# A change to a kernel

A Trainium2 kernel in Tile for eight cores. Each change is traced through the code before it is run; then its result is given, and at the end why.

## The inputs

From the reference program:

~~~python
kernel_name = 'mk_macaron_d1_jaxref_r8_86ccf9'
~~~

The reference program's inputs, by name, type and shape, before any split over the cores:

~~~text
L0_attn_hidden_states: bfloat16 [8, 256, 256]
L0_attn_Wq: bfloat16 [256, 256]
L0_attn_Wk: bfloat16 [256, 64]
L0_attn_Wv: bfloat16 [256, 64]
L0_attn_Wo: bfloat16 [256, 256]
L0_ffn_W_fc: bfloat16 [1024, 256]
L0_ffn_W_proj: bfloat16 [256, 1024]
~~~

## The kernel

This version passes the check below.

~~~python
import numpy as np
from contextlib import ExitStack
import ml_dtypes
from concourse import bass, mybir
from concourse.masks import make_identity
from concourse.replica_groups import PhysicalAddress, get_dma_mask_from_physical, logical_to_physical_core_id
BF = mybir.dt.bfloat16
F32 = mybir.dt.float32
ALU = mybir.AluOpType
ACTF = mybir.ActivationFunctionType
AX = mybir.AxisListType.X
ALL8 = ("core_a", "core_b", "hbm")
GROUPS = [list(range(8))]
EPS32 = float(np.finfo(np.float32).eps)
def input_shard_spec():
    return {
        "L0_attn_hidden_states": (ALL8, None, None),
        "L0_ffn_W_fc": (ALL8, None),
        "L0_ffn_W_proj": (None, ALL8),
    }
def rope_tables():
    freq = 1.0 / 10000.0 ** (np.arange(0, 8, 2, dtype=np.float32) / 8)
    ang = np.arange(256, dtype=np.float32)[None, :] * freq[:, None]
    cos, sin = np.cos(ang), np.sin(ang)
    tab = np.zeros((4, 32, 3, 256), np.float32)
    for e in range(8):
        c, s = cos[e // 2], sin[e // 2] * (1 if e % 2 else -1)
        tab[:, e, 0], tab[:, 16 + e, 0] = c, c
        tab[:, e, 1], tab[:, 16 + e, 1] = s, s
        tab[:, e, 2], tab[:, 16 + e, 2] = c, s
    tab[:, 8:16, 0] = 1.0
    tab[:, 8:16, 2] = 1.0
    return tab.reshape(128, 768).astype(ml_dtypes.bfloat16)
def kernel(tc, ins, outs):
    nc = tc.nc
    V, S, P, T = nc.vector, nc.scalar, nc.gpsimd, nc.tensor
    E = mybir.EngineType
    x_d, out = ins["L0_attn_hidden_states"], outs[0]
    table = nc.inline_tensor(rope_tables(), name="rope")
    with ExitStack() as es:
        one = es.enter_context(tc.sbuf_pool(name="one", bufs=1))
        psum = es.enter_context(tc.psum_pool(name="psum", bufs=2))
        def ps(tag, shape, dt=F32):
            return psum.tile(shape, dt, name=tag, tag=tag, bufs=dict(sc=4, mm=2, y=2)[tag])
        def sb(shape, dt, name):
            return one.tile(shape, dt, name=name)
        wfc = sb([128, 256], BF, "wfc")
        wpj = sb([128, 2, 128], BF, "wpj")
        x_in = sb([128, 2, 256], BF, "x_in")
        wq = sb([128, 2, 256], BF, "wq")
        wk = sb([128, 2, 64], BF, "wk")
        wv = sb([128, 2, 64], BF, "wv")
        wo = sb([128, 2, 256], BF, "wo")
        tab = sb([128, 3, 256], BF, "tab")
        cp = lambda ap: ap.rearrange("(c p) n -> p c n", p=128)
        nc.sync.dma_start(out=wfc[:], in_=ins["L0_ffn_W_fc"][:, :])
        nc.scalar.dma_start(out=wpj[:], in_=cp(ins["L0_ffn_W_proj"]))
        nc.sync.dma_start(out=x_in[:], in_=cp(x_d[0]))
        nc.sync.dma_start(out=wq[:], in_=cp(ins["L0_attn_Wq"]))
        nc.sync.dma_start(out=wk[:], in_=cp(ins["L0_attn_Wk"]))
        for c in range(2):
            nc.sync.dma_start(out=wo[:, c, :], in_=ins["L0_attn_Wo"].rearrange("(b c e) n -> c b e n", c=2, e=16)[c])
        nc.sync.dma_start(out=tab[:], in_=table[:, :].rearrange("p (k s) -> p k s", k=3))
        nc.sync.dma_start(out=wv[:], in_=cp(ins["L0_attn_Wv"]))
        es.enter_context(tc.manual_schedule(engines={E.PE, E.DVE, E.Activation, E.Pool}))
        S.preload_act_table_set("natural_log_exp_and_others")
        zero = sb([128, 512], BF, "zero")
        V.memset(zero[:], 0.0)
        cst = sb([128, 3], F32, "cst")
        V.memset(cst[:, 0:1], 4.0 * EPS32)
        V.memset(cst[:, 1:2], 1e-5)
        V.memset(cst[:, 2:3], -0.5)
        eps5 = cst[:, 1:2]
        def keep_warm(n):
            for _ in range(n):
                T.matmul(heat[:], lhsT=zero[:, 0:128], rhs=zero[:], start=True, stop=True)
        ident = sb([128, 128], BF, "ident")
        make_identity(nc, ident[:])
        ones = sb([128, 128], BF, "ones")
        mean1 = sb([128, 128], BF, "mean1")
        nsq = sb([128, 128], BF, "nsq")
        V.memset(ones[:], 1.0)
        V.memset(mean1[:], 1.0 / 256)
        V.memset(nsq[:], -1.0 / 128)
        wqx = sb([128, 2, 4, 4, 32], BF, "wqx")
        wkx = sb([128, 2, 2, 4, 32], BF, "wkx")
        wvc = sb([128, 2, 64], BF, "wvc")
        vaug = sb([128, 2, 4, 17], BF, "vaug")
        P.memset(wqx[:], 0.0)
        P.memset(wkx[:], 0.0)
        P.memset(vaug[:], 1.0)
        kz = sb([128, 4, 2, 128], BF, "kz")
        P.memset(kz[:], 0.0)
        ev1 = sb([128, 8, 2, 128], BF, "ev1")
        ev2 = sb([128, 8, 256], BF, "ev2")
        w1l = sb([128, 2, 128], BF, "w1l")
        w2l = sb([128, 256], BF, "w2l")
        def mm(shape, dt=F32):
            return ps("mm", shape, dt)
        def transpose2(dst, src, eng, w=128):
            tp = mm([128, 2, w], BF)
            for c in range(2):
                T.transpose(tp[:, c, :], src(c), ident[0:w, 0:w])
            (S.copy if eng is S else V.tensor_copy)(dst, tp[:])
        class Tern:
            def __init__(self, w3, name):
                self.w3 = w3
                self.sg, self.ab, self.sw, self.m = (sb([128, 64, 4], BF, f"{n}_{name}") for n in ("sg", "ab", "sw", "m"))
                self.q = sb([128, 256], BF, f"q_{name}")
                self.count = 64
                self.tot = sb([128, 4], F32, f"tot_{name}")
                self.sc = sb([128, 4], BF, f"sc_{name}")
                self.scb = self.sc[:].unsqueeze(1).to_broadcast([128, 64, 4])
            def act(self):
                S.activation(self.sg[:].rearrange("p e g -> p g e"), self.w3, ACTF.Sign)
                S.activation(self.ab[:].rearrange("p e g -> p g e"), self.w3, ACTF.Abs, scale=2.0)
            def total(self):
                V.tensor_reduce(self.tot[:], self.w3, axis=AX, op=ALU.add, apply_absolute_value=True)
            def act_sum(self):
                S.activation(self.sg[:].rearrange("p e g -> p g e"), self.w3, ACTF.Sign)
                for g in range(4):
                    S.activation(self.ab[:, :, g], self.w3[:, g, :], ACTF.Abs, scale=2.0, accum_out=self.tot[:, g:g + 1])
                self.count = 128
            def scale(self):
                V.tensor_scalar(self.sc[:], self.tot[:], 1.0 / self.count, 1e-8, op0=ALU.mult, op1=ALU.max)
            def signed(self):
                V.tensor_tensor(self.sw[:], self.sg[:], self.scb, op=ALU.mult)
            def mask(self):
                V.tensor_tensor(self.m[:], self.ab[:], self.scb, op=ALU.is_gt)
            def final(self, c):
                gs = slice(2 * c, 2 * c + 2)
                V.tensor_tensor(self.part(c).rearrange("p (g e) -> p e g", g=2), self.m[:, :, gs], self.sw[:, :, gs], op=ALU.mult)
            def part(self, c):
                return self.q[:, c * 128:(c + 1) * 128]
        fc = Tern(wfc[:].rearrange("p (g e) -> p g e", g=4), "fc")
        pj = Tern(wpj[:].rearrange("p c (g e) -> p (c g) e", g=2), "pj")
        xcT = sb([128, 2, 2, 128], BF, "xcT")
        xc = sb([128, 2, 256], BF, "xc")
        dg = sb([128, 2, 128], BF, "dg")
        class Ln1:
            def __init__(self, ck):
                self.ck = ck
                self.st, self.mv = sb([128, 6], F32, f"st_{ck}"), sb([128, 2], F32, f"mv_{ck}")
            def stats(self):
                V.bn_stats(self.st[:], x_in[:, self.ck, :])
            def aggr(self):
                V.bn_aggr(self.mv[:], self.st[:])
            def center(self):
                V.tensor_scalar(xc[:, self.ck, :], x_in[:, self.ck, :], self.mv[:, 0:1], None, op0=ALU.subtract)
            def floor(self):
                ve, c4 = sb([128, 1], F32, f"ve_{self.ck}"), sb([128, 1], F32, f"c4_{self.ck}")
                P.tensor_scalar(ve[:], self.mv[:, 1:2], 1e-5, None, op0=ALU.add)
                P.tensor_tensor(c4[:], ve[:], ve[:], op=ALU.mult)
                P.tensor_scalar(dg[:, self.ck, :], ident[:], c4[:], 1024 * EPS32, op0=ALU.mult, op1=ALU.mult)
            def transp(self, eng):
                transpose2(xcT[:, self.ck, :, :], lambda c: xc[:, self.ck, c * 128:(c + 1) * 128], eng)
        ln = [Ln1(0), Ln1(1)]
        cm = sb([128, 384], BF, "cm")
        def col_means():
            cps = mm([128, 384])
            for w_, o_, n_ in ((wq, 0, 256), (wk, 256, 64), (wv, 320, 64)):
                for c in range(2):
                    T.matmul(cps[:, o_:o_ + n_], lhsT=mean1[:], rhs=w_[:, c, :], start=c == 0, stop=c == 1)
            S.copy(cm[:], cps[:])
        cmq = cm[:, 0:256].rearrange("p (g j e) -> p j g e", g=4, j=4)
        cmk = cm[:, 256:320].rearrange("p (g e) -> p g e", g=4)
        def less(eng, dst, src, m):
            eng.tensor_tensor(dst, src, m, op=ALU.subtract)
        def prep_k():
            for c in range(2):
                srk = wk[:, c, :].rearrange("p (g e) -> p g e", g=4)
                dst = wkx[:, :, c, :, :]
                less(P, dst[:, 0, :, 0:16], srk, cmk)
                less(P, dst[:, 0, :, 16:24], srk[:, :, 0:8], cmk[:, :, 0:8])
                for par in range(2):
                    twice = lambda ap: ap[:, :, 1 - par:8:2].unsqueeze(2).to_broadcast([128, 4, 2, 4])
                    less(P, dst[:, 1, :, :].rearrange("p g (k e) -> p g k e", k=2)[:, :, :, par:8:2], twice(srk), twice(cmk))
        def prep_q(c):
            src = wq[:, c, :].rearrange("p (g j e) -> p j g e", g=4, j=4)
            less(V, wqx[:, c, :, :, 0:16], src, cmq)
            for par in range(2):
                less(P, wqx[:, c, :, :, 16 + par:24:2], src[:, :, :, 1 - par:8:2], cmq[:, :, :, 1 - par:8:2])
        def prep_v(c):
            less(V, wvc[:, c, :], wv[:, c, :], cm[:, 320:384])
        woc = sb([128, 2, 256], BF, "woc")
        wos = sb([128, 2], F32, "wos")
        def prep_o():
            V.tensor_reduce(wos[:], wo[:], axis=AX, op=ALU.add)
            V.tensor_scalar(wos[:], wos[:], 1.0 / 256, None, op0=ALU.mult)
            for c in range(2):
                V.tensor_scalar(woc[:, c, :], wo[:, c, :], wos[:, c:c + 1], None, op0=ALU.subtract)
        class Ffn:
            def __init__(self, xT, w, name):
                self.xT, self.w, self.name = xT, w, name
                self.r1, self.h, self.hh = (sb([128, 8, w], BF, f"{n}_{name}") for n in ("r1", "h", "hh"))
                self.z = {}
                self.vc = sb([w, 1], F32, f"ve_{name}"), sb([w, 1], F32, f"c4_{name}")
                self.lf = sb([w, 1], F32, f"fl_{name}"), sb([w, 1], F32, f"f_{name}")
                self.y = None
                self.x2q = sb([128, 2, w], BF, f"x2q_{name}")
            def cols(self, k):
                return slice(0, self.w) if k is None else slice(64 * k, 64 * k + 64)
            def rows(self, half):
                return slice(0, 8) if half is None else slice(4 * half, 4 * half + 4)
            def up(self, half, tag="mm", k=None):
                cs, rs = self.cols(k), self.rows(half)
                z = self.z[half, k] = ps(tag, [128, rs.stop - rs.start, cs.stop - cs.start])
                for r in range(rs.start, rs.stop):
                    for c in range(2):
                        T.matmul(z[:, r - rs.start, :], lhsT=ev1[:, r, c, :], rhs=self.xT[:, c, cs], start=c == 0, stop=c == 1)
            def relu(self, half, eng, k=None):
                dst, src = self.r1[:, self.rows(half), self.cols(k)], self.z[half, k][:]
                if eng is S:
                    S.activation(dst, src, ACTF.Relu)
                else:
                    V.tensor_scalar(dst, src, 0.0, None, op0=ALU.max)
            def times_self(self, eng, dst, src, half, k):
                at = (slice(None), self.rows(half), self.cols(k))
                if eng is S:
                    S.activation(dst[at], src[at], ACTF.Square)
                else:
                    eng.tensor_tensor(dst[at], src[at], src[at], op=ALU.mult)
            def square(self, half, eng=None, k=None):
                self.times_self(eng or V, self.h, self.r1, half, k)
            def square2(self, half, eng=None, k=None):
                self.times_self(eng or V, self.hh, self.h, half, k)
            def down_t(self, half):
                if half == 0:
                    self.y = ps("y", [128, 2, self.w])
                    T.matmul(self.y[:], lhsT=zero[:, 0:128], rhs=zero[:, 0:2 * self.w], start=True, stop=False)
                for r in range(4 * half, 4 * half + 4):
                    for d in range(2):
                        T.matmul(self.y[:, d, :], lhsT=ev2[:, r, d * 128:(d + 1) * 128], rhs=self.h[:, r, :],
                                 start=False, stop=r == 7 and d == 1)
            def power_t(self, half, ck):
                if half == 0:
                    self.ms = ps("sc", [128, self.w])
                    T.matmul(self.ms[:], lhsT=ones[:], rhs=dg[:, ck, :], start=True, stop=False)
                for r in range(4 * half, 4 * half + 4):
                    T.matmul(self.ms[:], lhsT=ones[:], rhs=self.hh[:, r, :], start=False, stop=r == 7)
            def squares(self, k=None, eng=P):
                cs = self.cols(k)
                eng.tensor_tensor(self.x2q[:, :, cs], self.xT[:, :, cs], self.xT[:, :, cs], op=ALU.mult)
            def variance(self):
                self.vg = ps("sc", [self.w, 2])
                for c in range(2):
                    T.matmul(self.vg[:, 1:2], lhsT=self.x2q[:, c, :], rhs=mean1[:, 0:1], start=c == 0, stop=c == 1)
            def power(self, half):
                for r in range(4 * half, 4 * half + 4):
                    T.matmul(self.vg[:, 0:1], lhsT=self.hh[:, r, :], rhs=ones[:, 0:1], start=r == 0, stop=r == 7)
            def down(self, half, tag="y"):
                if self.y is None:
                    self.y = ps(tag, [self.w, 256])
                for r in range(4 * half, 4 * half + 4):
                    T.matmul(self.y[:], lhsT=self.h[:, r, :], rhs=ev2[:, r, :], start=r == 0, stop=r == 7)
            def floor(self):
                ve, self.c4 = self.vc
                V.tensor_scalar(ve[:], self.vg[:, 1:2], 1e-5, None, op0=ALU.add)
                V.scalar_tensor_tensor(self.c4[:], ve[:], 4.0 * EPS32, ve[:], op0=ALU.mult, op1=ALU.mult)
            def factor(self):
                l, self.f = self.lf
                S.activation(l[:], self.vg[:, 0:1], ACTF.Ln, scale=4.0 / 1024, bias=self.c4[:])
                S.activation(self.f[:], l[:], ACTF.Exp, scale=-0.5)
            def add(self, dst, res):
                V.scalar_tensor_tensor(dst, self.y[:], self.f[:], res, op0=ALU.mult, op1=ALU.add)
        u1 = sb([128, 2, 2, 128], BF, "u1")
        x1T = sb([128, 2, 2, 128], BF, "x1T")
        xnT = sb([128, 2, 2, 128], BF, "xnT")
        x1c = sb([128, 2, 2, 128], BF, "x1c")
        qsb = sb([128, 4, 256], BF, "qsb")
        f1 = [Ffn(xcT[:, ck, :, :], 128, f"1{ck}") for ck in range(2)]
        rows = {}
        def row_ln(key, src, **kw):
            l = rows[key] = sb([128, 128], F32, f"rl_{key}")
            S.activation(l[:], src, ACTF.Ln, **kw)
        def row_exp(key):
            f = sb([128, 128], F32, f"rf_{key}")
            S.activation(f[:], rows[key][:], ACTF.Exp, scale=-0.5)
            rows[key] = f[:].unsqueeze(1).to_broadcast([128, 2, 128])
        def f_ln(ck):
            row_ln(f"f{ck}", f1[ck].ms[:], scale=4.0 / 1024)
        def f_exp(ck):
            row_exp(f"f{ck}")
        def half_ffn(ck):
            V.tensor_tensor(u1[:, ck, :, :], f1[ck].y[:], rows[f"f{ck}"], op=ALU.mult)
        def residual(ck):
            V.tensor_tensor(x1T[:, ck, :, :], u1[:, ck, :, :], xcT[:, ck, :, :], op=ALU.add)
        sq, m2 = (sb([128, 2, 2, 128], BF, "sq"), sb([128, 2, 128], BF, "m2"))
        mps, e2 = [None, None], [None, None]
        def mean(ck, tag):
            mps[ck] = ps(tag, [128, 128])
            for c in range(2):
                T.matmul(mps[ck][:], lhsT=mean1[:], rhs=u1[:, ck, c, :], start=c == 0, stop=c == 1)
        def sq_x(ck, eng):
            if eng is S:
                S.activation(sq[:, ck, :, :], x1T[:, ck, :, :], ACTF.Square)
            else:
                V.tensor_tensor(sq[:, ck, :, :], x1T[:, ck, :, :], x1T[:, ck, :, :], op=ALU.mult)
        def sq_mean(ck):
            S.activation(m2[:, ck, :], mps[ck][:], ACTF.Square)
        def var(ck, tag):
            e2[ck] = ps(tag, [128, 128])
            for c in range(2):
                T.matmul(e2[ck][:], lhsT=mean1[:], rhs=sq[:, ck, c, :], start=c == 0, stop=False)
            T.matmul(e2[ck][:], lhsT=nsq[:], rhs=m2[:, ck, :], start=False, stop=True)
        def n_ln(ck):
            row_ln(f"n{ck}", e2[ck][:], bias=eps5)
        def n_exp(ck):
            row_exp(f"n{ck}")
        def center_x(ck):
            V.tensor_tensor(x1c[:, ck, :, :], x1T[:, ck, :, :], mps[ck][:].unsqueeze(1).to_broadcast([128, 2, 128]), op=ALU.subtract)
        def norm_x(ck):
            P.tensor_tensor(xnT[:, ck, :, :], x1T[:, ck, :, :], rows[f"n{ck}"], op=ALU.mult)
        tabn = sb([128, 2, 3, 128], F32, "tabn")
        def table_k(ck):
            V.tensor_tensor(tabn[:, ck, 0:2, :], tab[:, 0:2, ck * 128:(ck + 1) * 128], rows[f"n{ck}"], op=ALU.mult)
        def table_q(ck):
            P.tensor_tensor(tabn[:, ck, 2, :], tab[:, 2, ck * 128:(ck + 1) * 128], rows[f"n{ck}"][:, 0, :], op=ALU.mult)
        x1t = sb([128, 2, 256], BF, "x1t")
        def residual_t(ck):
            xt = ps("y", [128, 256])
            T.matmul(xt[:], lhsT=ident[:], rhs=x_in[:, ck, :], start=True, stop=False)
            for c in range(2):
                T.matmul(xt[:, c * 128:(c + 1) * 128], lhsT=u1[:, ck, c, :], rhs=ident[:], start=False, stop=c == 1)
            S.copy(x1t[:, ck, :], xt[:])
        kps, qps, vps = [None, None], [None, None], [None, None]
        def proj_k(ck, tag):
            kps[ck] = ps(tag, [128, 2, 128])
            for ab in range(2):
                for c in range(2):
                    T.matmul(kps[ck][:, ab, :], lhsT=wkx[:, ab, c, :, :], rhs=x1T[:, ck, c, :], start=c == 0, stop=c == 1)
        def proj_q(ck, n, *tags):
            qps[ck] = []
            for j0 in range(0, 4, n):
                t = ps(tags[j0 // n], [128, n, 128])
                for j in range(n):
                    for c in range(2):
                        T.matmul(t[:, j, :], lhsT=wqx[:, c, j0 + j, :, :], rhs=x1T[:, ck, c, :], start=c == 0, stop=c == 1)
                qps[ck].append(t)
        def proj_v(ck, tag, eng):
            vps[ck] = ps(tag, [128, 64])
            for c in range(2):
                T.matmul(vps[ck][:], lhsT=xnT[:, ck, c, :], rhs=wvc[:, c, :], start=c == 0, stop=c == 1)
            (S.copy if eng is S else V.tensor_copy)(vaug[:, ck, :, 0:16], vps[ck][:].rearrange("p (g e) -> p g e", g=4))
        ktmp = sb([128, 2, 2, 128], BF, "ktmp")
        def rope_k(ck):
            V.tensor_tensor(ktmp[:, ck, :, :], kps[ck][:], tabn[:, ck, 0:2, :], op=ALU.mult)
        def add_k(ck, g, eng):
            row = slice(32 * g, 32 * g + 32)
            eng.tensor_tensor(kz[row, g, ck, :], ktmp[row, ck, 0, :], ktmp[row, ck, 1, :], op=ALU.add)
        def rope_q(ck, a=0, b=128):
            V.tensor_tensor(qsb[:, :, ck * 128 + a:ck * 128 + b], qps[ck][0][:, :, a:b], tabn[:, ck, 2:3, a:b].to_broadcast([128, 4, b - a]), op=ALU.mult)
        CH = [(64 * i, 64) for i in range(4)]
        pt = [sb([128, 2, 4, 4, w], BF, f"pt_{i}") for i, (_, w) in enumerate(CH)]
        def score(i, gs, ts):
            s0, w = CH[i]
            g, m, t0, n = gs.start, gs.stop - gs.start, ts.start, ts.stop - ts.start
            t = ps("sc", [128, n, m, 4, w])
            for b in range(m):
                for k in range(n):
                    T.matmul(t[:, k, b, :, :], lhsT=kz[:, g + b, t0 + k, :], rhs=qsb[:, :, s0:s0 + w], start=True, stop=True)
            S.activation(pt[i][:, ts, gs, :, :], t[:], ACTF.Exp, scale=0.25)
        o = [None] * 4
        every = [sb([128, 8, 256], BF, "every_0")] + [sb([64, 8, 256], BF, f"every_{i}") for i in (1, 2)]
        onT2, x2T2, x2, fin = ([sb(shape, dt, f"{n}_{f}") for f in range(2)] for n, shape, dt in (
            ("onT", [128, 2, 128], BF), ("x2T", [128, 2, 128], BF), ("x2", [128, 256], F32), ("fin", [128, 256], BF)))
        half_of = lambda t, i: t[s0_f(i)][:, :, CH[i][0] % 128:CH[i][0] % 128 + CH[i][1]]
        s0_f = lambda i: CH[i][0] // 128
        onT, x2T = [half_of(onT2, i) for i in range(4)], [half_of(x2T2, i) for i in range(4)]
        blank = sb([128, 512], BF, "blank")
        f2 = [Ffn(x2T2[f][:], 128, f"2{f}") for f in range(2)]
        def pv(i):
            o[i] = ps("y", [128, 8, 17])
            for g in range(4):
                for b in range(2):
                    for tch in range(2):
                        T.matmul(o[i][:, 2 * g + b, :], lhsT=pt[i][:, tch, g, 2 * b:2 * b + 2, :].rearrange("p c s -> p (c s)"), rhs=vaug[:, tch, g, :], start=tch == 0, stop=tch == 1)
        def inv_o(i):
            rec = sb([128, CH[i][1] // 8], F32, f"rec_{i}")
            V.reciprocal(rec[:], o[i][:, :, 16])
            return rec
        def norm_o(i, rec):
            n = CH[i][1] // 8
            on = sb([128, n, 16], BF, f"on_{i}")
            V.tensor_tensor(on[:], o[i][:, :, 0:16], rec[:].unsqueeze(2).to_broadcast([128, n, 16]), op=ALU.mult)
            return on[:].rearrange("p h e -> p (h e)")
        def turn_o(i, onf):
            tp = mm([128, 128], BF)
            T.transpose(tp[:], onf, ident[:])
            V.tensor_copy(onT[i], tp[:].rearrange("p (c s) -> p c s", c=2))
        def proj_t(i):
            s0, w = CH[i]
            xp = mm([128, 2, w])
            for d in range(2):
                for c in range(2):
                    T.matmul(xp[:, d, :], lhsT=woc[:, c, d * 128:(d + 1) * 128], rhs=onT[i][:, c, :], start=c == 0, stop=c == 1)
            V.tensor_tensor(x2T[i], xp[:], x1c[:, s0 // 128, :, s0 % 128:s0 % 128 + w], op=ALU.add)
        def proj(f, tag="y", eng=S):
            y2 = ps(tag, [128, 256])
            T.matmul(y2[:], lhsT=ident[:], rhs=x1t[:, f, :], start=True, stop=False)
            for c in range(2):
                T.matmul(y2[:], lhsT=onT2[f][:, c, :], rhs=wo[:, c, :], start=False, stop=c == 1)
            return lambda: (S.copy if eng is S else V.tensor_copy)(x2[f][:], y2[:])
        good = sb([128, 2, 32], BF, "good")
        NF = 16
        bad, mine, seen, flag = sb([NF, 64], BF, "bad"), sb([NF, 32], BF, "mine"), sb([NF, 8, 32], BF, "seen"), sb([1, 1], F32, "flag")
        V.memset(mine[:], 0.0)
        def inside(i, rec):
            n = CH[i][1] // 8
            cs = slice(n * i, n * i + n)
            P.tensor_scalar(good[:, 0, cs], rec[:], 1e-25, None, op0=ALU.is_gt)
            P.tensor_scalar(good[:, 1, cs], rec[:], 1e25, None, op0=ALU.is_lt)
        def count():
            tot = ps("mm", [NF, 64])
            T.matmul(tot[:], lhsT=ones[:, 0:NF], rhs=good[:].rearrange("p a n -> p (a n)"), start=True, stop=True)
            return tot
        def raise_flag(tot):
            V.tensor_scalar(bad[:], tot[:], 127.5, None, op0=ALU.is_lt, op1=ALU.add, accum_out=mine[:, 0:1])
        def any_flag():
            V.tensor_reduce(flag[:], seen[0:1, :, :], axis=mybir.AxisListType.XY, op=ALU.add)
        def load_flag():
            return nc.values_load(flag[:].bitcast(mybir.dt.int32), engines=[E.PE, E.DVE, E.Activation, E.Pool, E.SP], min_val=0, max_val=2 ** 31 - 1,
                                  skip_runtime_bounds_check_because="a count, as the bits of a float that is not negative")
        def exact():
            with tc.For_i(0, 4, 1) as g:
                one_g = bass.ds(g, 1)
                oes = ps("y", [128, 2, 4, 17])
                for ck in range(2):
                    for b in range(2):
                        sc = ps("sc", [128, 2, 256])
                        for c in range(2):
                            T.matmul(sc[:, c, :], lhsT=qsb[:, 2 * b + c, ck * 128:(ck + 1) * 128], rhs=kz[:, one_g, :, :].rearrange("p g t s -> p (g t s)"), start=True, stop=True)
                        top, pe, pT = ex_m[b], ex_p[b], ex_t[b]
                        V.tensor_reduce(top[:], sc[:], axis=AX, op=ALU.max)
                        V.tensor_scalar(top[:], top[:], -0.25, None, op0=ALU.mult)
                        tp = mm([128, 2, 2, 128], BF)
                        for c in range(2):
                            S.activation(pe[:, c, :], sc[:, c, :], ACTF.Exp, scale=0.25, bias=top[:, c:c + 1])
                            for t in range(2):
                                T.transpose(tp[:, c, t, :], pe[:, c, t * 128:(t + 1) * 128], ident[:])
                        V.tensor_copy(pT[:], tp[:])
                        for c in range(2):
                            for t in range(2):
                                T.matmul(oes[:, ck, 2 * c + b, :], lhsT=pT[:, c, t, :], rhs=vaug[:, t, one_g, :].rearrange("p g e -> p (g e)"), start=t == 0, stop=t == 1)
                    V.reciprocal(ex_r[:], oes[:, ck, :, 16])
                    V.tensor_tensor(ex_o[:, ck, :, one_g, :, :].rearrange("p c g b e -> p c (g b) e"), oes[:, ck, :, 0:16].rearrange("p (c b) e -> p c b e", c=2),
                                    ex_r[:].rearrange("p (c b) -> p c b", c=2).unsqueeze(3).to_broadcast([128, 2, 2, 16]), op=ALU.mult)
            for ck in range(2):
                transpose2(onT2[ck][:], lambda c: ex_o[:, ck, c, :, :, :].rearrange("p g b e -> p (g b e)"), V)
        ex_m, ex_r = [sb([128, 2], F32, f"ex_m{b}") for b in range(2)], sb([128, 4], F32, "ex_r")
        ex_o = sb([128, 2, 2, 4, 2, 16], BF, "ex_o")
        ex_p = [sb([128, 2, 256], BF, f"ex_p{b}") for b in range(2)]
        ex_t = [sb([128, 2, 2, 128], BF, f"ex_t{b}") for b in range(2)]
        with tc.collective(replica_groups=GROUPS, shared_outs=[ev1[:], ev2[:]], sems=2) as cc:
            a, b = cc.sems
            heat = ps("y", [128, 512])
            keep_warm(7)
            fc.act()
            fc.total()
            fc.scale()
            fc.signed()
            fc.mask()
            for c in range(2):
                fc.final(c)
            pj.act_sum()
            for c in range(2):
                tp = mm([128, 128], BF)
                T.transpose(tp[:], fc.part(c), ident[:])
                (S.copy, V.tensor_copy)[c](w1l[:, c, :], tp[:])
                if c == 0:
                    ln[0].stats()
            n1 = cc.remote_dma_broadcast_einops(ev1[:], w1l[:], remote_sem=a, repeat="R p c f -> S p R c f")
            pj.scale()
            ln[0].aggr()
            pj.signed()
            pj.mask()
            ln[0].center()
            for c in range(2):
                pj.final(c)
            keep_warm(2)
            col_means()
            ln[0].transp(S)
            ln[1].stats()
            transpose2(w2l[:].rearrange("p (c d) -> p c d", c=2), pj.part, S)
            ln[1].aggr()
            ln[1].center()
            n2 = cc.remote_dma_broadcast_einops(ev2[:], w2l[:], remote_sem=b, repeat="R p f -> S p R f")
            ln[0].floor()
            ln[1].transp(S)
            ln[1].floor()
            cc.wait_inc(a, n1, acquire=[ev1[:]])
            cc.wait_inc(b, n2, acquire=[ev2[:]])
        prep_k()
        for c in range(2):
            prep_q(c)
            prep_v(c)
        prep_o()
        for ck in range(2):
            for half in range(2):
                f1[ck].up(half, "sc")
        for ck in range(2):
            for half in range(2):
                f1[ck].relu(half, S)
        f1[0].square(0)
        f1[0].square(1)
        f1[0].square2(0)
        f1[0].square2(1)
        f1[0].down_t(0)
        f1[0].down_t(1)
        f1[0].power_t(0, 0)
        f1[0].power_t(1, 0)
        f_ln(0)
        f_exp(0)
        f1[1].square(0)
        f1[1].square(1)
        f1[1].square2(0)
        f1[1].square2(1)
        f1[1].down_t(0)
        f1[1].down_t(1)
        half_ffn(0)
        residual(0)
        sq_x(0, V)
        mean(0, "mm")
        sq_mean(0)
        f1[1].power_t(0, 1)
        f1[1].power_t(1, 1)
        f_ln(1)
        var(0, "mm")
        proj_k(0, "sc")
        proj_q(0, 4, "sc")
        center_x(0)
        n_ln(0)
        f_exp(1)
        n_exp(0)
        residual_t(0)
        half_ffn(1)
        residual(1)
        table_k(0)
        table_q(0)
        mean(1, "mm")
        sq_x(1, S)
        sq_mean(1)
        rope_k(0)
        residual_t(1)
        rope_q(0, 0, 64)
        var(1, "mm")
        add_k(0, 0, V)
        add_k(0, 1, V)
        add_k(0, 2, P)
        add_k(0, 3, P)
        norm_x(0)
        proj_k(1, "y")
        n_ln(1)
        n_exp(1)
        rope_q(0, 64, 128)
        table_k(1)
        rope_k(1)
        add_k(1, 0, V)
        add_k(1, 1, V)
        add_k(1, 2, P)
        add_k(1, 3, P)
        table_q(1)
        low, high, both = slice(0, 2), slice(2, 4), slice(0, 2)
        one_g = [slice(g, g + 1) for g in range(4)]
        recs, onf = [None] * 4, [None] * 4
        def finish(i):
            recs[i] = inv_o(i)
            onf[i] = norm_o(i, recs[i])
        for i in range(2):
            for gs in (low, high):
                score(i, gs, slice(0, 1))
        proj_q(1, 4, "y")
        rope_q(1)
        center_x(1)
        norm_x(1)
        proj_v(0, "mm", V)
        for gs in (low, high):
            score(0, gs, slice(1, 2))
        proj_v(1, "mm", V)
        for gs in (low, high):
            score(1, gs, slice(1, 2))
        score(2, one_g[0], both)
        V.memset(blank[:], 0.0)
        for e in every:
            n = e.shape[0]
            nc.sync.dma_start(out=e[:].rearrange("p (a b) f -> p a (b f)", b=2), in_=blank[0:n, :].unsqueeze(1).to_broadcast([n, 4, 512]))
        pv(0)
        finish(0)
        inside(0, recs[0])
        score(2, one_g[1], both)
        score(2, one_g[2], both)
        pv(1)
        recs[1] = inv_o(1)
        turn_o(0, onf[0])
        onf[1] = norm_o(1, recs[1])
        inside(1, recs[1])
        score(2, one_g[3], both)
        score(3, one_g[0], both)
        proj_t(0)
        f2[0].squares(0)
        turn_o(1, onf[1])
        score(3, one_g[1], both)
        proj_t(1)
        f2[0].squares(1)
        score(3, one_g[2], both)
        f2[0].up(None, "sc", 0)
        f2[0].relu(None, V, 0)
        score(3, one_g[3], both)
        pv(2)
        finish(2)
        f2[0].square(None, V, 0)
        f2[0].up(None, "sc", 1)
        f2[0].relu(None, S, 1)
        pv(3)
        recs[3] = inv_o(3)
        turn_o(2, onf[2])
        f2[0].square2(None, S, 0)
        evac0 = proj(0, "sc")
        onf[3] = norm_o(3, recs[3])
        inside(2, recs[2])
        inside(3, recs[3])
        f2[0].square(None, V, 1)
        proj_t(2)
        f2[1].squares(0)
        turn_o(3, onf[3])
        evac0()
        f2[0].variance()
        pieces = [(0, 0, 128), (1, 0, 64), (1, 64, 64)]
        def send(cc, i):
            f, p0, n = pieces[i]
            return cc.remote_dma_broadcast_einops(every[i][:], fin[f][p0:p0 + n, :], remote_sem=cc.sems[i], repeat="R p f -> S p R f")
        def route(arm, rank):
            first = arm.logical - arm.logical % 8
            phys = lambda r: logical_to_physical_core_id(first + r, arm.node_id_4, trn_type="TRN2")
            return PhysicalAddress.from_phys(phys(0)), get_dma_mask_from_physical(phys(rank), phys(0))
        def store(i):
            f, p0, n = pieces[i]
            nc.sync.dma_start(out=out[:, f * 128 + p0:f * 128 + p0 + n, :].rearrange("r p d -> p r d"), in_=every[i][:])
        with tc.collective(replica_groups=GROUPS, shared_outs=[e[:] for e in every] + [seen[:]], sems=4) as cc:
            f2[0].down(0)
            f2[0].floor()
            f2[0].square2(None, V, 1)
            proj_t(3)
            f2[1].squares(1)
            f2[1].up(None, "sc", 0)
            f2[1].relu(None, S, 0)
            tot = count()
            raise_flag(tot)
            nf = cc.remote_dma_broadcast_einops(seen[:], mine[:], remote_sem=cc.sems[3], repeat="R p f -> S p R f")
            f2[1].up(0, "sc", 1)
            f2[1].relu(0, S, 1)
            f2[1].up(1, "sc", 1)
            f2[1].relu(1, S, 1)
            f2[0].power(0)
            f2[0].power(1)
            f2[0].factor()
            f2[1].square(None, V, 0)
            f2[0].down(1)
            f2[1].square(0, V, 1)
            f2[1].square(1, V, 1)
            f2[1].square2(None, V, 0)
            f2[0].add(fin[0][:], x2[0][:])
            f2[1].variance()
            evac1 = proj(1, "mm")
            f2[1].square2(0, S, 1)
            f2[1].square2(1, S, 1)
            evac1()
            f2[1].floor()
            f2[1].down(0, "sc")
            f2[1].power(0)
            f2[1].power(1)
            f2[1].factor()
            f2[1].down(1)
            f2[1].add(fin[1][:], x2[1][:])
            for arm in tc.SwitchCoreId([E.Pool], n=256):
                rank = arm.logical % 8
                to, mask = route(arm, rank)
                for i, (f, p0, n) in enumerate(pieces):
                    cc.remote_dma(every[i][:, rank, :], fin[f][p0:p0 + n, :], remote_sem=cc.sems[i], pid=to.pnc, routing_id=to.rid, dma_engine_mask=mask)
                if rank == 0:
                    for i in range(3):
                        cc.wait_inc(cc.sems[i], sum(route(arm, r)[1].bit_count() for r in range(8)), acquire=[every[i][:]])
            cc.wait_inc(cc.sems[3], nf, acquire=[seen[:]])
        for i in range(3):
            store(i)
        any_flag()
        redo = load_flag()
        with tc.If(redo > 0):
            exact()
            for i in range(4):
                proj_t(i)
            for f in range(2):
                g = f2[f]
                g.y = None
                g.squares(None, V)
                for half in range(2):
                    g.up(half, "sc")
                    g.relu(half, S)
                    g.square(half)
                    g.square2(half)
                    g.down(half)
                g.variance()
                for half in range(2):
                    g.power(half)
                g.floor()
                g.factor()
                proj(f)()
                g.add(fin[f][:], x2[f][:])
            with tc.collective(replica_groups=GROUPS, shared_outs=[e[:] for e in every], sems=3) as cc:
                ns = [send(cc, i) for i in range(3)]
                for i in range(3):
                    cc.wait_inc(cc.sems[i], ns[i], acquire=[every[i][:]])
            for i in range(3):
                store(i)
~~~

## The check

Each version is built for the chip and then run in the instruction-level simulator with its race detector on. The run must end, and the outputs must be finite and agree with the reference within bounds. A version can fail by a data race, a semaphore race, a deadlock, NaN or inf, wrong values, a read of memory that it has not written, or a refusal by the build. The simulator fills memory that was never written with NaN and refuses most reads of bytes that still belong to an earlier tile. Tile gives a tile its slot at its first write; tiles of one tag take their slots in the order in which the code first writes them, while other ready work may be reordered; a deadlock over slots is found when the kernel is built.

## Change 1, to the kernel above

~~~diff
--- before.py
+++ after.py
@@ -311,11 +311,9 @@
             V.tensor_tensor(x1c[:, ck, :, :], x1T[:, ck, :, :], mps[ck][:].unsqueeze(1).to_broadcast([128, 2, 128]), op=ALU.subtract)
         def norm_x(ck):
             P.tensor_tensor(xnT[:, ck, :, :], x1T[:, ck, :, :], rows[f"n{ck}"], op=ALU.mult)
-        tabn = sb([128, 2, 3, 128], F32, "tabn")
-        def table_k(ck):
-            V.tensor_tensor(tabn[:, ck, 0:2, :], tab[:, 0:2, ck * 128:(ck + 1) * 128], rows[f"n{ck}"], op=ALU.mult)
-        def table_q(ck):
-            P.tensor_tensor(tabn[:, ck, 2, :], tab[:, 2, ck * 128:(ck + 1) * 128], rows[f"n{ck}"][:, 0, :], op=ALU.mult)
+        tabn = sb([128, 2, 1, 128], F32, "tabn")
+        def table_q(ck, eng):
+            eng.tensor_tensor(tabn[:, ck, 0, :], tab[:, 2, ck * 128:(ck + 1) * 128], rows[f"n{ck}"][:, 0, :], op=ALU.mult)
         x1t = sb([128, 2, 256], BF, "x1t")
         def residual_t(ck):
             xt = ps("y", [128, 256])
@@ -342,14 +340,15 @@
             for c in range(2):
                 T.matmul(vps[ck][:], lhsT=xnT[:, ck, c, :], rhs=wvc[:, c, :], start=c == 0, stop=c == 1)
             (S.copy if eng is S else V.tensor_copy)(vaug[:, ck, :, 0:16], vps[ck][:].rearrange("p (g e) -> p g e", g=4))
-        ktmp = sb([128, 2, 2, 128], BF, "ktmp")
+        ktmp, ksum = sb([128, 2, 2, 128], F32, "ktmp"), sb([128, 2, 128], F32, "ksum")
         def rope_k(ck):
-            V.tensor_tensor(ktmp[:, ck, :, :], kps[ck][:], tabn[:, ck, 0:2, :], op=ALU.mult)
-        def add_k(ck, g, eng):
+            V.tensor_tensor(ktmp[:, ck, :, :], kps[ck][:], tab[:, 0:2, ck * 128:(ck + 1) * 128], op=ALU.mult)
+            V.tensor_tensor(ksum[:, ck, :], ktmp[:, ck, 0, :], ktmp[:, ck, 1, :], op=ALU.add)
+        def norm_k(ck, g, eng):
             row = slice(32 * g, 32 * g + 32)
-            eng.tensor_tensor(kz[row, g, ck, :], ktmp[row, ck, 0, :], ktmp[row, ck, 1, :], op=ALU.add)
+            eng.tensor_tensor(kz[row, g, ck, :], ksum[row, ck, :], rows[f"n{ck}"][row, 0, :], op=ALU.mult)
         def rope_q(ck, a=0, b=128):
-            V.tensor_tensor(qsb[:, :, ck * 128 + a:ck * 128 + b], qps[ck][0][:, :, a:b], tabn[:, ck, 2:3, a:b].to_broadcast([128, 4, b - a]), op=ALU.mult)
+            V.tensor_tensor(qsb[:, :, ck * 128 + a:ck * 128 + b], qps[ck][0][:, :, a:b], tabn[:, ck, :, a:b].to_broadcast([128, 4, b - a]), op=ALU.mult)
         CH = [(64 * i, 64) for i in range(4)]
         pt = [sb([128, 2, 4, 4, w], BF, f"pt_{i}") for i, (_, w) in enumerate(CH)]
         def score(i, gs, ts):
@@ -529,37 +528,35 @@
         proj_k(0, "sc")
         proj_q(0, 4, "sc")
         center_x(0)
+        rope_k(0)
         n_ln(0)
         f_exp(1)
         n_exp(0)
         residual_t(0)
         half_ffn(1)
+        table_q(0, V)
+        norm_k(0, 2, P)
+        norm_k(0, 3, P)
+        norm_k(0, 0, V)
+        norm_k(0, 1, V)
+        rope_q(0, 0, 64)
         residual(1)
-        table_k(0)
-        table_q(0)
         mean(1, "mm")
         sq_x(1, S)
         sq_mean(1)
-        rope_k(0)
         residual_t(1)
-        rope_q(0, 0, 64)
+        rope_q(0, 64, 128)
+        proj_k(1, "y")
+        norm_x(0)
         var(1, "mm")
-        add_k(0, 0, V)
-        add_k(0, 1, V)
-        add_k(0, 2, P)
-        add_k(0, 3, P)
-        norm_x(0)
-        proj_k(1, "y")
+        rope_k(1)
         n_ln(1)
         n_exp(1)
-        rope_q(0, 64, 128)
-        table_k(1)
-        rope_k(1)
-        add_k(1, 0, V)
-        add_k(1, 1, V)
-        add_k(1, 2, P)
-        add_k(1, 3, P)
-        table_q(1)
+        norm_k(1, 0, V)
+        norm_k(1, 1, V)
+        norm_k(1, 2, P)
+        norm_k(1, 3, P)
+        table_q(1, P)
         low, high, both = slice(0, 2), slice(2, 4), slice(0, 2)
         one_g = [slice(g, g + 1) for g in range(4)]
         recs, onf = [None] * 4, [None] * 4
~~~

### Trace

**Step 1. The hunks.**
- Hunk 1: `tabn` shrinks from `[128, 2, 3, 128]` to `[128, 2, 1, 128]` F32. `table_k` goes. `table_q` takes an engine and writes index 0.
- Hunk 2: `ktmp` becomes F32 and `ksum` `[128, 2, 128]` F32 is new. `rope_k` multiplies `kps` by raw `tab`, then adds into `ksum`. `norm_k` replaces `add_k` and writes `kz[row, g, ck, :]`. `rope_q` reads `tabn[:, ck, :, a:b]`.
- Hunk 3: the call order between `center_x(0)` and the scores changes. It touches PSUM tags "sc", "mm" and "y" and the queues of PE, DVE, Activation and Pool. No semaphore, collective or DMA line changes.

**Step 2. Names and space.** Does anything still call `table_k` or `add_k`, or index `tabn` at 2? The old calls all sit in the removed lines of hunk 3, and `exact()` uses only `qsb`, `kz` and `vaug`. The only reader of `tabn` is `rope_q`, which now takes the whole length-1 dimension.

Bytes per partition: `tabn` goes from 3072 to 1024, `ktmp` from 1024 to 2048, and `ksum` adds 1024. The sum is 4096 before and 4096 after, so space is unchanged.

**Step 3. Shapes and operands.**
- `table_q`: the output is `[128, 128]`, `tab[:, 2, ck * 128:...]` is `[128, 128]`, and `rows[...][:, 0, :]` is `[128, 128]` from the broadcast view `[128, 2, 128]`. All are SBUF, so Pool for ck=1 is legal.
- `rope_k`, first line: `kps[ck][:]` is `[128, 2, 128]` in PSUM, and `tab[:, 0:2, ...]` is `[128, 2, 128]` in SBUF. The Trainium skill's PSUM page allows a VectorE instruction one PSUM tensor input, and here there is one. The second line is SBUF only.
- `norm_k`: for g=3, `row` is 96:128. `kz[row, 3, ck, :]`, `ksum[row, ck, :]` and `rows[...][row, 0, :]` are each `[32, 128]`. Pool handles g=2 and 3 and touches no PSUM.
- `rope_q`: `tabn[:, ck, :, a:b]` is `[128, 1, 64]`, broadcast to `[128, 4, 64]`, matching `qps[ck][0][:, :, a:b]`. For ck=1 the width is 128.

The VectorE page warns about two SBUF inputs starting in different quadrants. For `norm_k` on DVE, g=0 starts both inputs at partition 0 and g=1 starts both at 32, so neither instruction is of that kind. The Pool ones start both inputs at 64 or 96.

**Step 4. Is the arithmetic the same?** Before: kz = k_a·(cos·n) + k_b·(sin·n). After: kz = (k_a·cos + k_b·sin)·n. The factor n depends on the column (token) only, and `row_exp` gives it on every partition because `mean1` and `nsq` as lhsT spread the mean over 128 rows. The same factor therefore comes out of the bracket.

Which rows of kz are filled? Rows 32g to 32g+31 of slice g, as before. The other rows keep the zeros of `P.memset(kz[:], 0.0)`. Rows 24 to 31 of each block have `tab` zero at indices 0 and 1, and `ktmp` there is a finite product with zero. Intermediates are now F32, so rounding shrinks if anything.

**Step 5. Who writes each operand before its first read?** `manual_schedule` names PE, DVE, Activation and Pool, so code order is taken as queue order on those engines.
- `rope_k(0)` reads `kps[0]`, written by `proj_k(0, "sc")` three calls earlier, and `tab`, filled by the early sync DMA.
- `table_q(0, V)` and `norm_k(0, ...)` read `rows["n0"]`. Is it still the Ln tile at that point? `n_exp(0)` is called before `residual_t(0)`, and `row_exp` replaces the entry with the exp view, so `[:, 0, :]` has its three dimensions.
- `rope_q(0, 0, 64)` follows `table_q(0, V)` on the same queue. Tile puts the wait between them.
- `rope_k(1)` follows `proj_k(1, "y")`, which reads `x1T[:, 1]`, written by `residual(1)` higher up.
- `norm_k(1, ...)` and `table_q(1, P)` come after `n_exp(1)`. `rope_q(1)` on DVE comes later still, after `proj_q(1, 4, "y")`.

Every new read has its writer earlier in the code.

**Step 6. Slots of "y" (2).** Order of first writes: `heat`, `f1[0].y`, `f1[1].y`, xt0, xt1, `kps[1]`, `qps[1]`.
- xt0 takes the slot of `f1[0].y`, freed by `half_ffn(0)`.
- xt1 takes that of `f1[1].y`, last read by `half_ffn(1)`, or xt0's after its copy. On DVE, `half_ffn(1)` waits for `f_exp(1)`, which waits for `f_ln(1)` only.
- `kps[1]` takes xt0's slot after `S.copy(x1t[:, 0, :], ...)`. That copy precedes `sq_x(1, S)` on Activation.
- `qps[1]` needs xt1 copied or `rope_k(1)` done, both earlier in code.

No cycle shows here.

**Step 7. Slots of "mm" (2) and "sc" (4).** "mm": mean0, var0, mean1, var1, then `proj_v(0)`. mean1 needs mean0 free, and its last reader `center_x(0)` is ahead. var1 needs var0 free, read by `n_ln(0)`, also ahead. `mps[1]` stays until `center_x(1)`, which precedes `proj_v(0, ...)`.

"sc": the four `up` tiles are read by `relu`. Then come ms0, ms1, `kps[0]` and `qps[0]`. The four first `score` tiles need ms0 (`f_ln(0)`), ms1 (`f_ln(1)`), `kps[0]` (now `rope_k(0)`, earlier than before) and `qps[0]` (`rope_q(0, 64, 128)`). All four readers stand above the scores.

**Step 8. Could the queues cross-wait?** PE: xt0, mean1, xt1, `proj_k(1)`, var1. DVE: `center_x(0)`, `rope_k(0)`, `half_ffn(1)`, `table_q(0)`, two `norm_k`, `rope_q(0)`, `residual(1)`, `rope_q(0, 64, 128)`, `rope_k(1)`, two `norm_k`. Activation: `n_ln(0)`, `f_exp(1)`, `n_exp(0)`, copy, `sq_x(1)`, `sq_mean(1)`, copy, `n_ln(1)`, `n_exp(1)`. Pool: two `norm_k(0)`, `norm_x(0)`, two `norm_k(1)`, `table_q(1)`.

Each wait points to an instruction earlier in code. One such chain: var1 waits for `sq_mean(1)`, that for mean1, that for `half_ffn(1)`, that for `f_exp(1)`. An edge set that always points backward has no cycle.

**Step 9. Ordering of shared memory.** `kz` slices are written by DVE (g=0, 1) and Pool (g=2, 3) at disjoint bytes. Every `score` matmul reads them after, and Tile tracks those accesses. Pool's `norm_k` reads `ksum` that DVE wrote, a cross-engine wait that Tile emits. `ksum` and `ktmp` are split by ck, so ck=1 overwrites nothing of ck=0. `tabn[:, 1]` written by Pool does not overlap the `tabn[:, 0]` bytes that `rope_q(0, ...)` reads.

For PSUM, each tile is padded to its own bank, and DVE reads of `qps[0]` meet PE writes only in other tiles.

**Step 10. Weighing.** No fault was found. The riskiest new access is Pool's read of `ksum[row, ck, :]` together with `rows[f"n{ck}"][row, 0, :]`. It is closed by `V.tensor_tensor(ksum[:, ck, :], ...)` in `rope_k` and by `n_exp(ck)`, both above each `norm_k` call. The forecast is that the version passes.

Verdict before the run: it passes the check (chance of passing: 93 in 100).

### Result

The version passed the check.

## Why change 1 passed

A near version deadlocked:

~~~text
concourse.bass_interp.DeadlockException: Deadlock detected!
Tile mm_517 (needed by I-518, InstMatmult from kernel.py::304) is waiting for a slot of tag 'mm' (without tag= or offset=, a tile's tag is its name) of pool 'psum' (bufs=2); all of that tag's slots are held by mm_445, mm_500.
If the tiles on a line above must be live at the same time, raise bufs= for their tag or give some of them another tag.
Core 0, ins I-519, InstMatmult from kernel.py::304 deadlocked waiting for instruction I-518, InstMatmult from kernel.py::304 to start in instruction I-519
[cut]
~~~

From that version to this one:

~~~diff
--- before.py
+++ after.py
@@ -528,4 +528,5 @@
         proj_k(0, "sc")
         proj_q(0, 4, "sc")
+        center_x(0)
         rope_k(0)
         n_ln(0)
@@ -568,5 +569,4 @@
         proj_q(1, 4, "y")
         rope_q(1)
-        center_x(0)
         center_x(1)
         norm_x(1)
~~~

Rule, from the message and the code: tag 'mm' has two slots, and a tile keeps one until its last reader has run. `center_x(0)` is the last reader of `mps[0]`. While `center_x(1)` stays behind `rope_q(1)`, `center_x(0)` must therefore stand on DVE ahead of anything that depends on `var(1, "mm")`.

The near version put `center_x(0)` after `rope_q(1)`. The message names mm_517, whose matmul at kernel.py::304 is, counted from the printed hunk headers, `var`'s `lhsT=mean1[:], rhs=sq[:, ck, c, :]`, so ck=1. The holders mm_445 and mm_500 are then likely `mps[0]` and `mps[1]`; `n_ln(0)` had let `e2[0]` go. The cycle read from the code is:
- `var(1)` waits for a slot, which needs `center_x(0)` or `center_x(1)`.
- Both stand on DVE behind `norm_k(1, 0, V)`, which reads `rows["n1"]`.
- That row comes from `n_exp(1)`, after `n_ln(1)`, which reads `e2[1]`, the tile `var(1)` could not start.

Here `center_x(0)` stands right after `proj_q(0, 4, "sc")` and needs only `x1T[:, 0]` and `mps[0]`. It releases the mean's slot long before `var(1)`, so `mps[1]` may stay until `center_x(1)`. The kernel before the change had it in the same place.

On a chip. No chip run of this version is shown, and a pass in the simulator leaves that open.

The trace in hindsight. The forecast was right. Step 7 decided it, with "its last reader `center_x(0)` is ahead"; step 8 then walked the queues.

Step 7 is false in "mean1 needs mean0 free", and "var1 needs var0 free" says too little. Either free slot serves: in the near version mean1 evidently took var0's slot, and var1 was the tile that starved. `var(1)` needs both older tiles gone, since mean1 keeps one slot, and both readers do stand above it.

Step 6 is false in "waits for `f_ln(1)` only": `f_exp(1)` also stands behind `n_ln(0)` on Activation, as step 8 lists. Its "`kps[1]` takes xt0's slot" is not settled either: if xt1 took xt0's slot, `kps[1]` takes the one that `half_ffn(1)` freed, and both of those readers stand above it.

Step 2 is too narrow in "`exact()` uses only": it also reads `ident` and its own `ex_` tiles, none of which the change touches.

Step 5's queue order from `manual_schedule` was assumed. The pass settles that no deadlock over slots arises when the kernel is built.

To carry over. When calls are reordered under a fixed schedule, list for each PSUM tag the readers of every live tile, and check for each next tile of that tag that at least one slot is free or belongs to a tile none of whose readers depends on that next tile or on work that stands behind its first write on that engine's queue, or stands on its queue behind work that does.
